# Compressed interaction network over gathered embeddings, followed by a dense tower

A Trainium2 kernel in raw Bass, and a series of changes to it. Each change is traced through the code, then its result is given.

The kernel handles 1024 samples in 8 blocks of 128, and each block in two steps that each take 8 of the 16 embedding elements. Pool gathers embeddings, ACT and DVE split them into high and low parts, and PE folds them in bank `M1`, which ACT copies into `xp`; PE then fills PSUM slots with selected rows, DVE multiplies them into `prod`, and PE contracts the products into the banks `X1B` and `X2B`. ACT copies results from PSUM to SBUF and builds `bd`, while PE uses banks `M0` and `M1` for transposes of `x2`, Gram products and the third layer, one block behind. The pooled sums land in `z`, and three dense layers close the kernel. Counting semaphores, compared with values computed from the step number u and the block number k, order all engines.

## The inputs

The reference program's inputs, by name, type and shape:

~~~text
dense_ctx: float32 [1024, 16]
ids: int32 [1024, 24]
tbl_0: float32 [125000, 16]
tbl_1: float32 [1000, 16]
tbl_2: float32 [1000, 16]
tbl_3: float32 [1000, 16]
tbl_4: float32 [12500, 16]
tbl_5: float32 [12500, 16]
tbl_6: float32 [1250, 16]
tbl_7: float32 [1250, 16]
tbl_8: float32 [1250, 16]
tbl_9: float32 [125000, 16]
tbl_10: float32 [125000, 16]
tbl_11: float32 [12500, 16]
tbl_12: float32 [1250, 16]
tbl_13: float32 [12500, 16]
tbl_14: float32 [12500, 16]
tbl_15: float32 [1250, 16]
tbl_16: float32 [1250, 16]
tbl_17: float32 [1000, 16]
tbl_18: float32 [1250, 16]
tbl_19: float32 [125000, 16]
tbl_20: float32 [1000, 16]
tbl_21: float32 [12500, 16]
tbl_22: float32 [1250, 16]
tbl_23: float32 [125000, 16]
W_top1: float32 [208, 512]
b_top1: float32 [512]
W_top2: float32 [512, 256]
b_top2: float32 [256]
W_top3: float32 [256, 1]
L0_rec_W0: float32 [576, 64]
L0_rec_W1: float32 [1536, 64]
L0_rec_W2: float32 [1536, 64]
~~~

## The kernel

This version passes the check below.

~~~python
from contextlib import ExitStack
import concourse.bass as bass
from concourse import mybir
ALU = mybir.AluOpType
ACT = mybir.ActivationFunctionType
F32 = mybir.dt.float32
F32R = mybir.dt.float32r
I32 = mybir.dt.int32
AX_X = mybir.AxisListType.X
B, F, D, H = 1024, 24, 16, 64
N_TABLES = F
DENSE = 16
TOP1, TOP2 = 512, 256
P = 128
NBLK = B // P
HS = P // 2
NU = 2 * NBLK
DH = D // 2
NT = DH * HS
FP = 2
NC = F // FP
GRP = 8
NG = HS // GRP
GC = F + 1
SHIFTS = [[1, 2, 3, 4, 5], [6, 7, 8, 9, 10], [11, 0, 12]]
ROWS0 = [F * len(s) for s in SHIFTS]
BOTH = [ROWS0[0], ROWS0[1], F]
R0 = ROWS0[0]
SEL1 = 0
SEL0 = SEL1 + NC * P
SELT = SEL0 + 4 * R0
FOLD = SELT + 2 * F
N_SEL = FOLD + HS
IDENT = N_SEL
MASK = IDENT + P
N_CONST = MASK + GRP
ORDER = ["c0", "c1", "c2", "c3", "c4", "a", "c5", "b0", "c6", "b1", "c7", "b2", "c8", "c9", "c10", "c11"]
A_PLACE = ORDER.index("a")
NUMBER = {w: n for n, w in enumerate(w for w in ORDER if w != "a")}
LAST = [w for w in ORDER if w[0] == "c"]
HEAD = ["a", "b0", "b1", "b2"]
NZ = 3
def cin_tower(nc, t, out):
    with ExitStack() as ctx:
        def sb(name, shape, dt=F32):
            return ctx.enter_context(nc.sbuf_tensor(name, shape, dt))
        def sem(name):
            return ctx.enter_context(nc.semaphore(name))
        ids_sb = sb("ids_sb", [P, NBLK * F], I32)
        idx = sb("idx", [P, F], I32)
        emb = sb("emb", [P, F, D])
        consts = sb("consts", [P, N_CONST])
        sel = sb("sel", [P, N_SEL], F32R)
        parts = sb("parts", [P, D, P], F32R)
        xp = sb("xp", [P, HS, D], F32R)
        a0 = sb("a0", [P, 2, NT])
        x1 = sb("x1", [P, 2, 2, NT])
        prod = sb("prod", [P, NZ, 2, NT])
        x2 = sb("x2", [P, HS, D])
        x2t = sb("x2t", [P, NG, P])
        bd = sb("bd", [P, NG, 2, GRP, GC])
        gram = sb("gram", [P, GC, HS])
        z1h = sb("z1h", [P, 2, HS])
        z = sb("z", [P, 3, NBLK * HS])
        w0 = sb("w0", [P, 3, H])
        w0t = sb("w0t", [P, 3, H])
        w1 = sb("w1", [P, NC, H])
        w2 = sb("w2", [P, F, H])
        wt1 = sb("wt1", [P, 3, TOP1])
        wd = sb("wd", [P, TOP1])
        wt2 = sb("wt2", [P, TOP1 // P, TOP2])
        wt3 = sb("wt3", [P, TOP2 // P])
        bt1 = sb("bt1", [P, TOP1 // P])
        bt2 = sb("bt2", [P, TOP2 // P])
        dense = sb("dense", [P, NBLK, DENSE])
        dt = sb("dt", [P, NBLK, HS])
        h1 = sb("h1", [P, TOP1 // P, 2, NBLK * HS])
        h2 = sb("h2", [P, TOP2 // P, 2, NBLK * HS])
        y = sb("y", [1, P, NBLK])
        ps = ctx.enter_context(nc.psum_tensor("ps", [P, 8, 512], F32))
        X1B, X2B, M0, M1 = 4, 5, 6, 7
        ids_loaded = sem("ids_loaded")
        consts_loaded = sem("consts_loaded")
        cin_loaded = sem("cin_loaded")
        dense_loaded = sem("dense_loaded")
        top_loaded = sem("top_loaded")
        idx_ready = sem("idx_ready")
        gathered = sem("gathered")
        zeroed = sem("zeroed")
        sel_ready = sem("sel_ready")
        w0_ready = sem("w0_ready")
        bd_ones = sem("bd_ones")
        hi_split = sem("hi_split")
        lo_split = sem("lo_split")
        xp_ready = sem("xp_ready")
        xp_copied = sem("xp_copied")
        filled = sem("filled")
        a0_copied = sem("a0_copied")
        multiplied = sem("multiplied")
        summed = sem("summed")
        x1_copied = sem("x1_copied")
        z1_reduced = sem("z1_reduced")
        z1_added = sem("z1_added")
        x2_copied = sem("x2_copied")
        x0t_ready = sem("x0t_ready")
        bd_built = sem("bd_built")
        x2t_ready = sem("x2t_ready")
        x2t_copied = sem("x2t_copied")
        gram_ready = sem("gram_ready")
        gram_copied = sem("gram_copied")
        z2_copied = sem("z2_copied")
        z3_ready = sem("z3_ready")
        z3_copied = sem("z3_copied")
        dense_turned = sem("dense_turned")
        dense_copied = sem("dense_copied")
        h1_ready = sem("h1_ready")
        h1_copied = sem("h1_copied")
        h2_ready = sem("h2_ready")
        h2_copied = sem("h2_copied")
        y_ready = sem("y_ready")
        y_copied = sem("y_copied")
        stored = sem("stored")
        ident = consts[:, IDENT:IDENT + P]
        mask = consts[:, MASK:MASK + GRP]
        def fills_before(u):
            return 4 + 16 * u
        def products_before(u):
            return 3 + 15 * u
        def slot(q):
            return 2 * (q % 2)
        block = ctx.enter_context(nc.Block())
        @block.sync
        def _(sp):
            sp.dma_start(ids_sb[:, :], t["ids"].rearrange("(s k) f -> s (k f)", k=NBLK)).then_inc(ids_loaded, 16)
            sp.dma_start(consts[:, :], t["consts"]).then_inc(consts_loaded, 16)
            for j, w in ((0, w0), (1, w0t)):
                sp.dma_start(w[0:R0, 0:2, :], t["W0_pairs"][j, 0:2 * R0, :].rearrange("(c r) o -> r c o", c=2)
                             ).then_inc(cin_loaded, 16)
                sp.dma_start(w[0:ROWS0[2], 2, :], t["W0_pairs"][j, 2 * R0:2 * R0 + ROWS0[2], :]
                             ).then_inc(cin_loaded, 16)
            sp.dma_start(w1[:, :, :], t["L0_rec_W1"].rearrange("(c r) o -> r c o", r=P)).then_inc(cin_loaded, 16)
            for p in range(2):
                sp.dma_start(w2[HS * p:HS * p + H, :, :], t["L0_rec_W2"].rearrange("(f h) o -> h f o", h=H)
                             ).then_inc(cin_loaded, 16)
            sp.dma_start(dense[:, :, :], t["dense_ctx"].rearrange("(s k) c -> s k c", k=NBLK)).then_inc(dense_loaded, 16)
            sp.wait_ge(zeroed, 3)
            for p in range(2):
                rows = slice(HS * p, HS * p + H)
                sp.dma_start(wt1[rows, :, :], t["W_top1"][0:3 * H, :].rearrange("(z r) m -> r z m", r=H)
                             ).then_inc(top_loaded, 16)
                sp.dma_start(wd[HS * p:HS * p + DENSE, :], t["W_top1"][3 * H:3 * H + DENSE, :]).then_inc(top_loaded, 16)
            sp.dma_start(wt2[:, :, :], t["W_top2"].rearrange("(r c) m -> r c m", r=P)).then_inc(top_loaded, 16)
            sp.dma_start(wt3[:, :], t["W_top3"].rearrange("(r c) m -> r (c m)", r=P)).then_inc(top_loaded, 16)
            sp.dma_start(bt1[:, :], t["b_top1"].rearrange("(r c) -> r c", r=P)).then_inc(top_loaded, 16)
            sp.dma_start(bt2[:, :], t["b_top2"].rearrange("(r c) -> r c", r=P)).then_inc(top_loaded, 16)
            sp.wait_ge(y_copied, 2)
            sp.dma_start(out.rearrange("(a s) k -> a (s k)", a=1), y[:, :, :].rearrange("a s k -> a (s k)")
                         ).then_inc(stored, 16)
            sp.wait_ge(stored, 16)
        N_CIN, N_TOP = 7 * 16, 8 * 16
        @block.gpsimd
        def _(pool):
            pool.memset(wd[:, :], 0.0).then_inc(zeroed, 1)
            pool.memset(dt[:, :, :], 0.0).then_inc(zeroed, 1)
            def gather():
                for f in range(F):
                    pool.indirect_dma_start(emb[:, f, :], None, t[f"tbl_{f}"],
                                            bass.IndirectOffsetOnAxis(ap=idx[:, f:f + 1], axis=0)
                                            ).then_inc(gathered, 16)
            pool.wait_ge(ids_loaded, 16)
            pool.tensor_copy(idx[:, :], ids_sb[:, 0:F]).then_inc(idx_ready, 1)
            pool.wait_ge(idx_ready, 1)
            with pool.Fori(0, NBLK - 1) as k:
                gather()
                pool.wait_ge(lo_split, k + 1)
                pool.tensor_copy(idx[:, :], ids_sb[:, bass.ds(k * F + F, F)]).then_inc(idx_ready, 1)
                pool.wait_ge(idx_ready, k + 2)
            gather()
        @block.scalar
        def _(act):
            def split_high(k):
                act.wait_ge(gathered, (k + 1) * (16 * F))
                act.wait_ge(xp_ready, 2 * k)
                for p in range(2):
                    rows = slice(HS * p, HS * p + HS)
                    ins = nc.scalar.activation(parts[rows, :, HS * p:HS * p + F],
                                               emb[rows, :, :].rearrange("s f d -> s d f"), ACT.Copy)
                ins.then_inc(hi_split, 1)
            def copy_xp(k, h):
                act.wait_ge(xp_ready, 2 * k + h + 1)
                nc.scalar.activation(xp[:, :, DH * h:DH * h + DH].rearrange("r s d -> r d s"),
                                     ps[:, M1, :].rearrange("r (d s) -> r d s", s=HS),
                                     ACT.Copy).then_inc(xp_copied, 1)
            def copy_a0(u, n, q):
                act.wait_ge(filled, n + 1)
                s = slot(q)
                nc.scalar.activation(a0[0:R0, :, :], ps[0:R0, s:s + 2, :], ACT.Copy).then_inc(a0_copied, 1)
            def copy_x1(u, par, head=False):
                act.wait_ge(summed, products_before(u - 1) + NUMBER["b2"] + 1 if not head else 3)
                for twice in range(2):
                    for p in range(2):
                        ins = nc.scalar.activation(x1[HS * twice:HS * twice + H, par, p, :],
                                                   ps[HS * p:HS * p + H, X1B, :], ACT.Copy)
                ins.then_inc(x1_copied, 1)
            def copy_x2(u, h, last=False):
                act.wait_ge(summed, products_before(u) + (NC if last else len(NUMBER)))
                nc.scalar.activation(x2[:, :, DH * h:DH * h + DH], ps[:, X2B, :].rearrange("r (s d) -> r s d", d=DH),
                                     ACT.Copy).then_inc(x2_copied, 1)
            def build_bd(k):
                act.wait_ge(x0t_ready, k + 1)
                for j in range(GRP):
                    ins = nc.scalar.activation(bd[:, :, :, j, 0:F].rearrange("r g p f -> r (g p) f"),
                                               ps[:, M0, 0:NG * 2 * F].rearrange("r (a f) -> r a f", f=F),
                                               ACT.Copy, scale=mask[:, j:j + 1])
                ins.then_inc(bd_built, 1)
            def copy_x2t(k, j):
                act.wait_ge(x2t_ready, 2 * k + j + 1)
                nc.scalar.activation(x2t[:, 4 * j:4 * j + 4, :].rearrange("r g c -> r (g c)"), ps[:, M0 + j, :],
                                     ACT.Copy).then_inc(x2t_copied, 1)
            def copy_gram(k, j):
                act.wait_ge(gram_ready, 4 * k + j + 1)
                n = 2 * GRP
                nc.scalar.activation(gram[:, :, n * j:n * j + n].rearrange("r f s -> r s f"),
                                     ps[:, M0 + j % 2, 0:n * GC].rearrange("r (s f) -> r s f", f=GC),
                                     ACT.Copy).then_inc(gram_copied, 1)
            def copy_z3(k):
                act.wait_ge(z3_ready, k + 1)
                for p in range(2):
                    rows = slice(HS * p, HS * p + H)
                    ins = nc.scalar.activation(z[rows, 2, bass.ds(k * HS, HS)], ps[rows, M0 + p, 0:HS], ACT.Copy)
                ins.then_inc(z3_copied, 1)
            act.wait_ge(consts_loaded, 16)
            act.wait_ge(dense_turned, 1)
            act.wait_ge(zeroed, 3)
            for p in range(2):
                ins = nc.scalar.activation(
                    dt[HS * p:HS * p + DENSE, :, :],
                    ps[0:DENSE, X1B:X1B + 2, :].rearrange("c b (k s) -> c (b k) s", s=P)[:, :, HS * p:HS * p + HS],
                    ACT.Copy)
            ins.then_inc(dense_copied, 1)
            split_high(0)
            copy_xp(0, 0)
            copy_a0(0, 0, 0)
            copy_x1(0, 0, head=True)
            def odd_step(u, k, last=False):
                copy_x2(u - 1, 0)
                if not last:
                    split_high(k + 1)
                    copy_xp(k + 1, 0)
                    copy_a0(u + 1, fills_before(u) + A_PLACE, A_PLACE)
                build_bd(k)
                if not last:
                    copy_x1(u + 1, 0)
            def even_step(u, k, first=False):
                if not first:
                    copy_x2(u - 1, 1)
                copy_xp(k, 1)
                if not first:
                    copy_x2t(k - 1, 0)
                    copy_x2t(k - 1, 1)
                copy_a0(u + 1, fills_before(u) + A_PLACE, A_PLACE)
                if not first:
                    for j in range(4):
                        copy_gram(k - 1, j)
                copy_x1(u + 1, 1)
                if not first:
                    copy_z3(k - 1)
            even_step(0, 0, first=True)
            with act.Fori(0, NBLK - 1) as i:
                odd_step(2 * i + 1, i)
                even_step(2 * i + 2, i + 1)
            odd_step(NU - 1, NBLK - 1, last=True)
            copy_x2(NU - 1, 1, last=True)
            for j in range(2):
                copy_x2t(NBLK - 1, j)
            for j in range(4):
                copy_gram(NBLK - 1, j)
            copy_z3(NBLK - 1)
            act.wait_ge(top_loaded, N_TOP)
            for m in range(TOP1 // P):
                act.wait_ge(h1_ready, m + 1)
                for p in range(2):
                    ins = nc.scalar.activation(h1[:, m, p, :], ps[:, 2 * m + p, :], ACT.Relu, bias=bt1[:, m:m + 1])
                ins.then_inc(h1_copied, 1)
            for m in range(TOP2 // P):
                act.wait_ge(h2_ready, m + 1)
                for p in range(2):
                    ins = nc.scalar.activation(h2[:, m, p, :], ps[:, 2 * m + p, :], ACT.Relu, bias=bt2[:, m:m + 1])
                ins.then_inc(h2_copied, 1)
            for p in range(2):
                act.wait_ge(y_ready, p + 1)
                nc.scalar.activation(y[:, HS * p:HS * p + HS, :],
                                     ps[0:1, 4 + p, :].rearrange("a (k s) -> a s k", k=NBLK),
                                     ACT.Copy).then_inc(y_copied, 1)
        @block.vector
        def _(dve):
            def split_low(k):
                dve.wait_ge(hi_split, k + 1)
                for p in range(2):
                    rows = slice(HS * p, HS * p + HS)
                    c = HS * p
                    ins = nc.vector.tensor_tensor(parts[rows, :, c + F:c + 2 * F],
                                                  emb[rows, :, :].rearrange("s f d -> s d f"),
                                                  parts[rows, :, c:c + F], ALU.subtract)
                ins.then_inc(lo_split, 1)
            def multiply(what, par, nfill, nprod, q, n):
                dve.wait_ge(filled, nfill + 1)
                if n >= NZ:
                    dve.wait_ge(summed, nprod - NZ + 1)
                rows = P if what[0] == "c" else ROWS0[int(what[1])]
                other = x1[0:rows, par, :, :] if what[0] == "c" else a0[0:rows, :, :]
                nc.vector.tensor_tensor(prod[0:rows, n % NZ, :, :], ps[0:rows, slot(q):slot(q) + 2, :], other,
                                        ALU.mult).then_inc(multiplied, 1)
            def reduce_z1(u, h):
                dve.wait_ge(x1_copied, u + 1)
                nc.vector.tensor_reduce(z1h[:, h, :], ps[:, X1B, :].rearrange("r (s d) -> r s d", d=DH), AX_X, ALU.add
                                        ).then_inc(z1_reduced, 1)
            def add_z1(u, k):
                dve.wait_ge(z1_reduced, u + 1)
                nc.vector.tensor_tensor(z[:, 0, bass.ds(k * HS, HS)], z1h[:, 0, :], z1h[:, 1, :], ALU.add
                                        ).then_inc(z1_added, 1)
            def copy_z2(k):
                dve.wait_ge(gram_copied, 4 * k + 4)
                nc.vector.tensor_copy(z[:, 1, bass.ds(k * HS, HS)], gram[:, F, :]).then_inc(z2_copied, 1)
            def step(u, k, par, first=False, last=False):
                order = [w for w in (LAST if last else ORDER)]
                n = 0
                for q, what in enumerate(order):
                    if what == "a":
                        continue
                    if what == "c0":
                        dve.wait_ge(x1_copied, u + 1)
                    if what == "b0":
                        dve.wait_ge(a0_copied, u + 2)
                    multiply(what, par, fills_before(u) + q, products_before(u) + n, q, NZ + n)
                    n += 1
                    if q == 0:
                        reduce_z1(u, par)
                    if q == 2 and par == 1 and not last:
                        split_low(k + 1)
                    if q == 3 and par == 1:
                        add_z1(u, k)
                if par == 0 and not first:
                    copy_z2(k - 1)
            dve.memset(parts[:, :, :].bitcast(F32), 0.0).then_inc(zeroed, 1)
            dve.wait_ge(consts_loaded, 16)
            nc.vector.tensor_copy(sel[:, :], consts[:, 0:N_SEL]).then_inc(sel_ready, 1)
            nc.vector.tensor_copy(bd[:, :, :, :, F].rearrange("r g p j -> r (g p) j"),
                                  mask.unsqueeze(1).to_broadcast([P, 2 * NG, GRP])).then_inc(bd_ones, 1)
            dve.wait_ge(cin_loaded, N_CIN)
            for c in range(3):
                ins = nc.vector.tensor_tensor(w0[0:BOTH[c], c, :], w0[0:BOTH[c], c, :], w0t[0:BOTH[c], c, :], ALU.add)
            ins.then_inc(w0_ready, 1)
            split_low(0)
            dve.wait_ge(a0_copied, 1)
            for j in range(3):
                multiply(f"b{j}", 0, 1 + j, j, 1 + j, j)
            step(0, 0, 0, first=True)
            with dve.Fori(0, NBLK - 1) as i:
                step(2 * i + 1, i, 1)
                step(2 * i + 2, i + 1, 0)
            step(NU - 1, NBLK - 1, 1, last=True)
            copy_z2(NBLK - 1)
        @block.tensor
        def _(pe):
            def fill(what, q, h, free):
                s = slot(q)
                if free is not None:
                    pe.wait_ge(*free)
                if what[0] == "c":
                    col, m = SEL1 + int(what[1:]) * P, P
                else:
                    j = 0 if what == "a" else 1 + int(what[1])
                    col, m = SEL0 + j * R0, R0 if what == "a" else ROWS0[j - 1]
                for p in range(2):
                    rows = slice(HS * p, HS * p + 2 * F)
                    ins = nc.tensor.matmul(ps[0:m, s + p, :], sel[rows, col:col + m],
                                           xp[rows, :, DH * h:DH * h + DH],
                                           start=True, stop=True)
                ins.then_inc(filled, 1)
            def contract(what, nprod, n):
                pe.wait_ge(multiplied, nprod + 1)
                j = int(what[1:])
                if what[0] == "c":
                    rows, w, bank, end = P, w1[:, j, :], X2B, NC - 1
                else:
                    rows, w, bank, end = ROWS0[j], w0[0:ROWS0[j], j, :], X1B, 2
                for p in range(2):
                    ins = nc.tensor.matmul(ps[HS * p:HS * p + H, bank, :], w, prod[0:rows, n % NZ, p, :],
                                           start=j == 0, stop=j == end)
                ins.then_inc(summed, 1)
            def build_xp(k, h):
                for d in range(DH):
                    ins = nc.tensor.matmul(ps[:, M1, HS * d:HS * d + HS], parts[:, DH * h + d, :], sel[:, FOLD:FOLD + HS],
                                           start=True, stop=True)
                ins.then_inc(xp_ready, 1)
            def turn_x0(k):
                for g in range(NG):
                    ins = nc.tensor.matmul(ps[:, M0, 2 * F * g:2 * F * g + 2 * F], xp[:, GRP * g:GRP * g + GRP, :].rearrange("r s d -> r (s d)"),
                                           sel[:, SELT:SELT + 2 * F], start=True, stop=True)
                ins.then_inc(x0t_ready, 1)
            def turn_x2(k, j):
                for g in range(4):
                    gg = 4 * j + g
                    ins = nc.tensor.transpose(ps[:, M0 + j, P * g:P * g + P], x2[:, GRP * gg:GRP * gg + GRP, :].rearrange("r s d -> r (s d)"), ident)
                ins.then_inc(x2t_ready, 1)
            def grams(k, j):
                n = GRP * GC
                for g in range(2):
                    gg = 2 * j + g
                    for p in range(2):
                        ins = nc.tensor.matmul(ps[HS * p:HS * p + H, M0 + j % 2, n * g:n * g + n],
                                               x2t[:, gg, HS * p:HS * p + H],
                                               bd[:, gg, p, :, :].rearrange("r j f -> r (j f)"), start=True, stop=True)
                ins.then_inc(gram_ready, 1)
            def layer3(f0, f1):
                for f in range(f0, f1):
                    for p in range(2):
                        rows = slice(HS * p, HS * p + H)
                        ins = nc.tensor.matmul(ps[rows, M0 + p, 0:HS], w2[rows, f, :], gram[rows, f, :],
                                               start=f == 0, stop=f == F - 1)
                if f1 == F:
                    ins.then_inc(z3_ready, 1)
            def gram_extra(k, q, tail=False):
                if q == 3:
                    pe.wait_ge(x2_copied, 2 * k + 2)
                    pe.wait_ge(bd_built, k + 1)
                    turn_x2(k, 0)
                if q == 4:
                    if not tail:
                        pe.wait_ge(xp_copied, 2 * k + 4)
                    turn_x2(k, 1)
                if q == 6:
                    pe.wait_ge(x2t_copied, 2 * k + 1)
                    grams(k, 0)
                if q == 7:
                    pe.wait_ge(x2t_copied, 2 * k + 2)
                    grams(k, 1)
                if q == 9:
                    pe.wait_ge(gram_copied, 4 * k + 1)
                    grams(k, 2)
                if q == 11:
                    pe.wait_ge(gram_copied, 4 * k + 2)
                    grams(k, 3)
                if q == 13:
                    if tail:
                        pe.wait_ge(gram_copied, 4 * k + 4)
                    layer3(0, 8)
                if q == 14:
                    layer3(8, 16)
                if q == 15:
                    layer3(16, F)
            def extra(k, par, q, first, last):
                if par == 0:
                    if q == 1:
                        pe.wait_ge(xp_copied, 2 * k + 1)
                        build_xp(k, 1)
                    if not first:
                        gram_extra(k - 1, q)
                else:
                    if q == 2:
                        pe.wait_ge(xp_copied, 2 * k + 2)
                        turn_x0(k)
                    if q == 4 and not last:
                        pe.wait_ge(lo_split, k + 2)
                        build_xp(k + 1, 0)
            def step(u, k, par, first=False, last=False):
                order = LAST if last else ORDER
                filled_so_far = (HEAD if first else ORDER)[-2:] + order
                for q, what in enumerate(order):
                    old = filled_so_far[q]
                    if q < 2:
                        number = q - 2
                    elif old != "a":
                        number = NUMBER[old] if not last else q - 2
                    if what == "a":
                        pe.wait_ge(xp_copied, 2 * k + 2 + par)
                    if q == 13 and par == 0 and not first:
                        pe.wait_ge(gram_copied, 4 * k)
                    if old == "a":
                        fill(what, q, 1 - par if what[0] != "c" else par, (a0_copied, u + 2))
                    else:
                        fill(what, q, 1 - par if what[0] != "c" else par, (multiplied, products_before(u) + number + 1))
                        if old == "c0" and not first:
                            pe.wait_ge(x2_copied, u)
                        if old == "b0":
                            pe.wait_ge(z1_reduced, u + 1)
                        contract(old, products_before(u) + number, NZ + number)
                    extra(k, par, q, first, last)
            pe.wait_ge(consts_loaded, 16)
            pe.wait_ge(dense_loaded, 16)
            for k in range(NBLK):
                ins = nc.tensor.transpose(ps[0:DENSE, X1B + k // 4, P * (k % 4):P * (k % 4) + P], dense[:, k, :], ident)
            ins.then_inc(dense_turned, 1)
            pe.wait_ge(sel_ready, 1)
            pe.wait_ge(lo_split, 1)
            build_xp(0, 0)
            pe.wait_ge(xp_copied, 1)
            pe.wait_ge(w0_ready, 1)
            pe.wait_ge(cin_loaded, N_CIN)
            pe.wait_ge(bd_ones, 1)
            pe.wait_ge(dense_copied, 1)
            fill("a", 0, 0, None)
            fill("b0", 1, 0, None)
            fill("b1", 2, 0, (a0_copied, 1))
            fill("b2", 3, 0, (multiplied, 1))
            contract("b0", 0, 0)
            step(0, 0, 0, first=True)
            with pe.Fori(0, NBLK - 1) as i:
                step(2 * i + 1, i, 1)
                step(2 * i + 2, i + 1, 0)
            step(NU - 1, NBLK - 1, 1, last=True)
            done = products_before(NU - 1) + NC
            for n in (NC - 2, NC - 1):
                contract(f"c{n}", done - NC + n, NZ + n)
            for q in range(len(ORDER)):
                gram_extra(NBLK - 1, q, tail=True)
            pe.wait_ge(top_loaded, N_TOP)
            pe.wait_ge(z3_copied, NBLK)
            pe.wait_ge(z2_copied, NBLK)
            pe.wait_ge(z1_added, NBLK)
            for m in range(TOP1 // P):
                cols = slice(m, TOP1, TOP1 // P)
                for c in range(4):
                    for p in range(2):
                        rows = slice(HS * p, HS * p + HS)
                        w = wt1[rows, c, cols] if c < 3 else wd[rows, cols]
                        x = z[rows, c, :] if c < 3 else dt[rows, :, :].rearrange("r k s -> r (k s)")
                        ins = nc.tensor.matmul(ps[:, 2 * m + p, :], w, x, start=c == 0, stop=c == 3)
                ins.then_inc(h1_ready, 1)
            for m in range(TOP2 // P):
                for c in range(TOP1 // P):
                    pe.wait_ge(h1_copied, c + 1)
                    for p in range(2):
                        ins = nc.tensor.matmul(ps[:, 2 * m + p, :], wt2[:, c, m:TOP2:TOP2 // P], h1[:, c, p, :],
                                               start=c == 0, stop=c == TOP1 // P - 1)
                ins.then_inc(h2_ready, 1)
            for p in range(2):
                for c in range(TOP2 // P):
                    pe.wait_ge(h2_copied, c + 1)
                    ins = nc.tensor.matmul(ps[0:1, 4 + p, :], wt3[:, c:c + 1], h2[:, c, p, :],
                                           start=c == 0, stop=c == TOP2 // P - 1)
                ins.then_inc(y_ready, 1)
def selections():
    import numpy as np
    c = np.zeros((P, N_CONST), np.float32)
    for p in range(2):
        for part in range(2):
            for f in range(F):
                row = HS * p + F * part + f
                c[row, SEL1 + f * H:SEL1 + f * H + H] = 1
                for j in range(R0 // F):
                    c[row, SEL0 + F * j + f] = 1
                for n, shifts in enumerate(SHIFTS):
                    for j, shift in enumerate(shifts):
                        c[row, SEL0 + R0 * (1 + n) + F * j + (f - shift) % F] = 1
                c[row, SELT + F * p + f] = 1
    c[:, FOLD:FOLD + HS] = np.tile(np.eye(HS), (2, 1))
    c[:, IDENT:IDENT + P] = np.eye(P)
    c[:, MASK:MASK + GRP] = np.repeat(np.eye(GRP), D, axis=0)
    return c
def pair_rows(w):
    import numpy as np
    w = w.reshape(F, F, H)
    f = np.concatenate([np.arange(F) for s in SHIFTS for _ in s])
    g = np.concatenate([(np.arange(F) + shift) % F for s in SHIFTS for shift in s])
    return np.stack([w[f, g], w[g, f]])
_INS = ["dense_ctx", "ids"] + [f"tbl_{i}" for i in range(N_TABLES)] + [
    "W_top1", "b_top1", "W_top2", "b_top2", "W_top3", "L0_rec_W1", "L0_rec_W2"]
def kernel(**inputs):
    import numpy as _np
    import concourse.bacc as _bacc
    from concourse import mybir as _mybir
    from concourse.bass_utils import run_bass_kernel_spmd as _run
    nc = _bacc.Bacc("TRN2", target_bir_lowering=False, num_devices=1)
    arrays = {name: _np.ascontiguousarray(inputs[name]) for name in _INS}
    arrays["W0_pairs"] = _np.ascontiguousarray(pair_rows(_np.asarray(inputs["L0_rec_W0"])))
    arrays["consts"] = selections()
    tensors = {
        name: nc.dram_tensor(f"in_{name}_dram", a.shape, _mybir.dt.from_np(a.dtype), kind="ExternalInput").ap()
        for name, a in arrays.items()
    }
    out = nc.dram_tensor("out_0_dram", (B, 1), _mybir.dt.float32, kind="ExternalOutput").ap()
    cin_tower(nc, tensors, out)
    r = _run(nc, [{f"in_{name}_dram": a for name, a in arrays.items()}], core_ids=[0])
    return r.results[0]["out_0_dram"]
~~~

## The check

Each version is built for the chip and then run in the instruction-level simulator with its race detector on. The run must end, and the outputs must be finite and agree with the reference within bounds. A version can fail by a data race (a PSUM bank conflict among them), a semaphore race, a deadlock, NaN or inf, wrong values, a read of memory that it has not written, or a refusal by the build. The simulator fills memory that was never written with NaN and refuses most reads of bytes that still belong to an earlier tile.

## Change 1, to the kernel above

~~~diff
--- before.py
+++ after.py
@@ -443,8 +443,7 @@
                     pe.wait_ge(gram_copied, 4 * k + 2)
                     grams(k, 3)
                 if q == 13:
-                    if tail:
-                        pe.wait_ge(gram_copied, 4 * k + 4)
+                    pe.wait_ge(gram_copied, 4 * k + 4)
                     layer3(0, 8)
                 if q == 14:
                     layer3(8, 16)
@@ -458,7 +457,8 @@
                     if not first:
                         gram_extra(k - 1, q)
                 else:
-                    if q == 2:
+                    if q == 1:
+                        pe.wait_ge(z3_copied, k)
                         pe.wait_ge(xp_copied, 2 * k + 2)
                         turn_x0(k)
                     if q == 4 and not last:
~~~

The change makes every `layer3(0, 8)` wait for `gram_copied` and moves `turn_x0` from `q == 2` to `q == 1`, behind a wait on `z3_copied`. Two things are to be checked: whether every earlier read of bank `M0` has ended when `turn_x0(k)` writes it, and whether ACT can supply the awaited `gram_copied` and `z3_copied` counts without later work from PE.

Before `turn_x0(k)`, bank `M0` is read only by ACT: `build_bd(k - 1)`, `copy_x2t(k - 1, 0)`, `copy_gram` with j = 0 and 2, and `copy_z3(k - 1)`. In step 2k PE has waited for `bd_built` at k, `x2t_copied` at 2k - 1 and `gram_copied` at 4k. `copy_z3(k - 1)` reads `M0` with p = 0, then `M1` with p = 1, and the second copy raises `z3_copied` to k. The Trainium skill's PSUM page calls ACT's queue strict FIFO, so `pe.wait_ge(z3_copied, k)` covers the p = 0 read too. For k = 0 the bank has no earlier reader.

In `even_step(2k)` the four `copy_gram` calls need `grams` from `q` 6, 7, 9 and 11, all ahead of the wait at `q == 13`. `copy_x1` comes after them and needs `contract("b2")`, which stands ahead of `layer3(0, 8)` at `q == 13`. `copy_z3(k - 1)` needs `z3_ready` at k, which `layer3(16, F)` raises at `q == 15`. PE does not ask for `z3_copied` at k before `q == 1` of step 2k + 1, so both counts arrive.

Verdict: it passes the check.

Result: the version passed the check.

## Change 2, on top of change 1

~~~diff
--- before.py
+++ after.py
@@ -219,6 +219,8 @@
                                      ACT.Copy).then_inc(x2t_copied, 1)
             def copy_gram(k, j):
                 act.wait_ge(gram_ready, 4 * k + j + 1)
+                if j == 0:
+                    act.wait_ge(z2_copied, k)
                 n = 2 * GRP
                 nc.scalar.activation(gram[:, :, n * j:n * j + n].rearrange("r f s -> r s f"),
                                      ps[:, M0 + j % 2, 0:n * GC].rearrange("r (s f) -> r s f", f=GC),
@@ -443,7 +445,8 @@
                     pe.wait_ge(gram_copied, 4 * k + 2)
                     grams(k, 3)
                 if q == 13:
-                    pe.wait_ge(gram_copied, 4 * k + 4)
+                    if tail:
+                        pe.wait_ge(gram_copied, 4 * k + 4)
                     layer3(0, 8)
                 if q == 14:
                     layer3(8, 16)
~~~

The change limits the `gram_copied` wait inside `gram_extra` to the tail again and adds a wait on `z2_copied` before a block's first `copy_gram`. Two things are to be checked: whether `layer3(0, 8)` inside the loop still follows all four `copy_gram` calls of its block, and whether DVE can bring `z2_copied` to `k` without work that depends on `copy_gram(k, 0)`.

In an even step, `step` itself still runs `pe.wait_ge(gram_copied, 4 * k)` under `if q == 13 and par == 0 and not first:`, ahead of the fill. Only then does `extra` call `gram_extra(k - 1, q)`, whose `layer3(0, 8)` reads block k - 1. Each `copy_gram` adds one, four per block, so 4k stands for all copies of blocks 0 to k - 1. After the loop `tail` is true, and `gram_extra` waits for 4 * 7 + 4 = 32, which is all eight blocks. `layer3` therefore follows the four copies of its block in both places.

`copy_gram(k, 0)` stands in `even_step(2k + 2)`, or after the loop for k = 7. The count k comes from `copy_z2(k - 1)`, at the end of DVE's step 2k, which waits for `gram_copied` at 4k. That step needs `x1_copied` at 2k + 1 and `a0_copied` at 2k + 2; PE's step 2k needs `xp_copied` at 2k + 2, `x2_copied` at 2k and `x2t_copied` at 2k. ACT supplies all of them up to `even_step(2k)`, two steps before the new wait, so no circle closes.

Verdict: it passes the check.

Result: the version passed the check.

## Change 3, on top of change 2

~~~diff
--- before.py
+++ after.py
@@ -219,8 +219,6 @@
                                      ACT.Copy).then_inc(x2t_copied, 1)
             def copy_gram(k, j):
                 act.wait_ge(gram_ready, 4 * k + j + 1)
-                if j == 0:
-                    act.wait_ge(z2_copied, k)
                 n = 2 * GRP
                 nc.scalar.activation(gram[:, :, n * j:n * j + n].rearrange("r f s -> r s f"),
                                      ps[:, M0 + j % 2, 0:n * GC].rearrange("r (s f) -> r s f", f=GC),
~~~

The change removes the wait on `z2_copied` that preceded the first `copy_gram` of each block. Two things are to be checked: whether the remaining semaphores order the read of `gram` in `copy_z2(k - 1)` before the write in `copy_gram(k, 0)`, and whether the reads of `gram` by `layer3` for block `k - 1` have ended before that write.

`copy_z2(k - 1)` is the last DVE instruction of step 2k, and, for k below 7, the 15 products of step 2k + 1 stand behind it. The last of them brings `multiplied` to 3 + 15(2k + 2). The Trainium skill's PSUM page gives VectorE a strict FIFO queue, so that count comes after the read of `gram[:, F, :]`. PE waits for the count at `q == 1` of step 2k + 2 and issues `grams(k, 0)` at `q == 6`, and `copy_gram(k, 0)` waits for the resulting `gram_ready` of 4k + 1. For k = 7 the closing `contract(f"c{n}", ...)` calls wait for the last product of step 15 before the tail's `grams`. The read precedes the write.

`layer3` for block k - 1 is 48 matmuls at `q` 13, 14 and 15 of PE's step 2k, and the last raises `z3_ready` to k. The Trainium skill's TensorE page states that matmuls complete in program order, so all 48 have read `gram` by then. ACT waits for that count in `copy_z3(k - 1)`, in `even_step(2k)`, and reaches `copy_gram(k, 0)` two steps later.

Verdict: it passes the check.

Result: the version passed the check.

## Change 4, on top of change 1

~~~diff
--- before.py
+++ after.py
@@ -52,11 +52,11 @@
         consts = sb("consts", [P, N_CONST])
         sel = sb("sel", [P, N_SEL], F32R)
         parts = sb("parts", [P, D, P], F32R)
-        xp = sb("xp", [P, HS, D], F32R)
+        xp = sb("xp", [P, D, HS], F32R)
         a0 = sb("a0", [P, 2, NT])
         x1 = sb("x1", [P, 2, 2, NT])
         prod = sb("prod", [P, NZ, 2, NT])
-        x2 = sb("x2", [P, HS, D])
+        x2 = sb("x2", [P, D, HS])
         x2t = sb("x2t", [P, NG, P])
         bd = sb("bd", [P, NG, 2, GRP, GC])
         gram = sb("gram", [P, GC, HS])
@@ -162,20 +162,15 @@
         def _(pool):
             pool.memset(wd[:, :], 0.0).then_inc(zeroed, 1)
             pool.memset(dt[:, :, :], 0.0).then_inc(zeroed, 1)
-            def gather():
+            pool.wait_ge(ids_loaded, 16)
+            with pool.Fori(0, NBLK) as k:
+                pool.wait_ge(lo_split, k)
+                pool.tensor_copy(idx[:, :], ids_sb[:, bass.ds(k * F, F)]).then_inc(idx_ready, 1)
+                pool.wait_ge(idx_ready, k + 1)
                 for f in range(F):
                     pool.indirect_dma_start(emb[:, f, :], None, t[f"tbl_{f}"],
                                             bass.IndirectOffsetOnAxis(ap=idx[:, f:f + 1], axis=0)
                                             ).then_inc(gathered, 16)
-            pool.wait_ge(ids_loaded, 16)
-            pool.tensor_copy(idx[:, :], ids_sb[:, 0:F]).then_inc(idx_ready, 1)
-            pool.wait_ge(idx_ready, 1)
-            with pool.Fori(0, NBLK - 1) as k:
-                gather()
-                pool.wait_ge(lo_split, k + 1)
-                pool.tensor_copy(idx[:, :], ids_sb[:, bass.ds(k * F + F, F)]).then_inc(idx_ready, 1)
-                pool.wait_ge(idx_ready, k + 2)
-            gather()
         @block.scalar
         def _(act):
             def split_high(k):
@@ -188,8 +183,7 @@
                 ins.then_inc(hi_split, 1)
             def copy_xp(k, h):
                 act.wait_ge(xp_ready, 2 * k + h + 1)
-                nc.scalar.activation(xp[:, :, DH * h:DH * h + DH].rearrange("r s d -> r d s"),
-                                     ps[:, M1, :].rearrange("r (d s) -> r d s", s=HS),
+                nc.scalar.activation(xp[:, DH * h:DH * h + DH, :].rearrange("r d s -> r (d s)"), ps[:, M1, :],
                                      ACT.Copy).then_inc(xp_copied, 1)
             def copy_a0(u, n, q):
                 act.wait_ge(filled, n + 1)
@@ -204,7 +198,7 @@
                 ins.then_inc(x1_copied, 1)
             def copy_x2(u, h, last=False):
                 act.wait_ge(summed, products_before(u) + (NC if last else len(NUMBER)))
-                nc.scalar.activation(x2[:, :, DH * h:DH * h + DH], ps[:, X2B, :].rearrange("r (s d) -> r s d", d=DH),
+                nc.scalar.activation(x2[:, DH * h:DH * h + DH, :].rearrange("r d s -> r (d s)"), ps[:, X2B, :],
                                      ACT.Copy).then_inc(x2_copied, 1)
             def build_bd(k):
                 act.wait_ge(x0t_ready, k + 1)
@@ -219,6 +213,8 @@
                                      ACT.Copy).then_inc(x2t_copied, 1)
             def copy_gram(k, j):
                 act.wait_ge(gram_ready, 4 * k + j + 1)
+                if j == 0:
+                    act.wait_ge(z2_copied, k)
                 n = 2 * GRP
                 nc.scalar.activation(gram[:, :, n * j:n * j + n].rearrange("r f s -> r s f"),
                                      ps[:, M0 + j % 2, 0:n * GC].rearrange("r (s f) -> r s f", f=GC),
@@ -313,7 +309,7 @@
                                         ALU.mult).then_inc(multiplied, 1)
             def reduce_z1(u, h):
                 dve.wait_ge(x1_copied, u + 1)
-                nc.vector.tensor_reduce(z1h[:, h, :], ps[:, X1B, :].rearrange("r (s d) -> r s d", d=DH), AX_X, ALU.add
+                nc.vector.tensor_reduce(z1h[:, h, :], ps[:, X1B, :].rearrange("r (d s) -> r s d", d=DH), AX_X, ALU.add
                                         ).then_inc(z1_reduced, 1)
             def add_z1(u, k):
                 dve.wait_ge(z1_reduced, u + 1)
@@ -375,7 +371,7 @@
                 for p in range(2):
                     rows = slice(HS * p, HS * p + 2 * F)
                     ins = nc.tensor.matmul(ps[0:m, s + p, :], sel[rows, col:col + m],
-                                           xp[rows, :, DH * h:DH * h + DH],
+                                           xp[rows, DH * h:DH * h + DH, :].rearrange("r d s -> r (d s)"),
                                            start=True, stop=True)
                 ins.then_inc(filled, 1)
             def contract(what, nprod, n):
@@ -396,13 +392,13 @@
                 ins.then_inc(xp_ready, 1)
             def turn_x0(k):
                 for g in range(NG):
-                    ins = nc.tensor.matmul(ps[:, M0, 2 * F * g:2 * F * g + 2 * F], xp[:, GRP * g:GRP * g + GRP, :].rearrange("r s d -> r (s d)"),
+                    ins = nc.tensor.matmul(ps[:, M0, 2 * F * g:2 * F * g + 2 * F], xp[:, :, GRP * g:GRP * g + GRP],
                                            sel[:, SELT:SELT + 2 * F], start=True, stop=True)
                 ins.then_inc(x0t_ready, 1)
             def turn_x2(k, j):
                 for g in range(4):
                     gg = 4 * j + g
-                    ins = nc.tensor.transpose(ps[:, M0 + j, P * g:P * g + P], x2[:, GRP * gg:GRP * gg + GRP, :].rearrange("r s d -> r (s d)"), ident)
+                    ins = nc.tensor.transpose(ps[:, M0 + j, P * g:P * g + P], x2[:, :, GRP * gg:GRP * gg + GRP], ident)
                 ins.then_inc(x2t_ready, 1)
             def grams(k, j):
                 n = GRP * GC
@@ -475,8 +471,6 @@
                         number = NUMBER[old] if not last else q - 2
                     if what == "a":
                         pe.wait_ge(xp_copied, 2 * k + 2 + par)
-                    if q == 13 and par == 0 and not first:
-                        pe.wait_ge(gram_copied, 4 * k)
                     if old == "a":
                         fill(what, q, 1 - par if what[0] != "c" else par, (a0_copied, u + 2))
                     else:
@@ -557,7 +551,7 @@
                 c[row, SELT + F * p + f] = 1
     c[:, FOLD:FOLD + HS] = np.tile(np.eye(HS), (2, 1))
     c[:, IDENT:IDENT + P] = np.eye(P)
-    c[:, MASK:MASK + GRP] = np.repeat(np.eye(GRP), D, axis=0)
+    c[:, MASK:MASK + GRP] = np.tile(np.eye(GRP), (D, 1))
     return c
 def pair_rows(w):
     import numpy as np
~~~

The change stores `xp` and `x2` with `D` before `HS`, adapts their accesses and the mask, rolls the gather loop, adds a `z2_copied` wait and drops a `gram_copied` wait from `step`. Two things are to be checked: whether all writers and readers of `xp`, `x2`, `X1B` and `bd` agree on one element order, and whether `layer3` still follows every `copy_gram` of its block.

`build_xp` and the flat `copy_xp` put element d of sample s at 64d + s, `fill` streams that order, and `reduce_z1` reads `X1B` as `(d s)`. `copy_x2` keeps it in `x2`. With the slices of `turn_x0`, `bd` row 8d + j belongs to sample j of its group, which `np.tile(np.eye(GRP), (D, 1))` matches. The order agrees throughout. For `layer3`, `gram_extra` still waits for `gram_copied` at 4 * k + 4 at `q == 13` in every call, so the wait dropped from `step` repeated it.

What decides is the shape of an operand. In `turn_x0`, `xp[:, :, GRP * g:GRP * g + GRP]` is the first operand after the output, the stationary one, which takes one free dimension. Its slice has 16 rows at a step of 64 and 8 elements at a step of 1. A merged pattern needs 8 elements per step of 8, but the rows lie 64 apart, so two free dimensions remain and the matmul cannot be built.

`turn_x2` has the same fault with `x2`, but is first traced in step 2; `turn_x0` comes in step 1.

Verdict: the build refuses it.

Result: the version was refused by the build.

~~~text
AssertionError: matmul: the stationary operand (lhsT) lowers to [[1024, 128], [64, 16], [1, 8]], which must be a [K, M] pattern with exactly one free dimension (got 3 dims including the partition dim); slice or rearrange lhsT so its free dims merge (the compiler back end: "RHS AP can only have one free dimension")
  line 504, in _: step(2 * i + 1, i, 1)
  line 483, in step: extra(k, par, q, first, last)
  line 459, in extra: turn_x0(k)
  line 395, in turn_x0: ins = nc.tensor.matmul(ps[:, M0, 2 * F * g:2 * F * g + 2 * F], xp[:, :, GRP * g:GRP * g + GRP],
~~~

## Change 5, to the kernel above

~~~diff
--- before.py
+++ after.py
@@ -375,7 +375,7 @@
                 for p in range(2):
                     rows = slice(HS * p, HS * p + 2 * F)
                     ins = nc.tensor.matmul(ps[0:m, s + p, :], sel[rows, col:col + m],
-                                           xp[rows, :, DH * h:DH * h + DH],
+                                           xp[rows, DH * h:DH * h + DH, :].rearrange("r d s -> r (d s)"),
                                            start=True, stop=True)
                 ins.then_inc(filled, 1)
             def contract(what, nprod, n):
@@ -396,7 +396,7 @@
                 ins.then_inc(xp_ready, 1)
             def turn_x0(k):
                 for g in range(NG):
-                    ins = nc.tensor.matmul(ps[:, M0, 2 * F * g:2 * F * g + 2 * F], xp[:, GRP * g:GRP * g + GRP, :].rearrange("r s d -> r (s d)"),
+                    ins = nc.tensor.matmul(ps[:, M0, 2 * F * g:2 * F * g + 2 * F], xp[:, :, GRP * g:GRP * g + GRP],
                                            sel[:, SELT:SELT + 2 * F], start=True, stop=True)
                 ins.then_inc(x0t_ready, 1)
             def turn_x2(k, j):
~~~

The change makes `fill` and `turn_x0` index `xp` with `D` as the middle axis and `HS` as the last. Two things are to be checked: whether the slice of `xp` in `fill` supplies, from its declared shape, the `NT` columns that the output in `ps` has, and whether the slice in `turn_x0` stays inside the last axis and names `GRP` samples by `D` elements.

`xp` is still declared `[P, HS, D]`, which is 64 by 16 per partition, and `copy_xp` still writes it that way. In `fill`, `xp[rows, DH * h:DH * h + DH, :]` slices the axis of 64 to 8 and keeps all 16 of the last, so the moving operand has 8 * 16 = 128 columns. The names in `.rearrange("r d s -> r (d s)")` relabel the axes and change no length. The output `ps[0:m, s + p, :]` is a whole bank of 512 columns, and a matmul writes one output column per moving column. 128 against 512 cannot be built, and the first call, `fill("a", 0, 0, None)`, already has it.

In `turn_x0`, `xp[:, :, GRP * g:GRP * g + GRP]` cuts the last axis of 16. For g = 0 and 1 the slice stays inside, but names 64 samples by 8 elements, 512 in all, against 128 output partitions. For g = 2 it asks for 16 to 24, past the end. This second fault comes later, because `turn_x0` is first traced in step 1, after the opening fills.

Verdict: the build refuses it.

Result: the version was refused by the build.

~~~text
AssertionError: matmul output free dimension mismatch: expected 128 (rhs free dimension), but got 512
  line 584, in kernel: cin_tower(nc, tensors, out)
  line 364, in cin_tower: @block.tensor
  line 503, in _: fill("a", 0, 0, None)
  line 377, in fill: ins = nc.tensor.matmul(ps[0:m, s + p, :], sel[rows, col:col + m],
~~~
